# A change to a kernel

A Trainium2 kernel in raw Bass. Each change is traced through the code before it is run; then its result is given, and at the end why.

## The inputs

From the reference program:

~~~python
kernel_name = 'mk_seq_postln_d1_jaxref_r4_d93ed7'
~~~

The reference program's inputs, by name, type and shape:

~~~text
L0_attn_x: float32 [2, 2048, 256]
L0_attn_w_dw: float32 [256, 3]
L0_attn_w_pw: float32 [256, 256]
L0_attn_w_qkv: float32 [768, 256]
L0_attn_w_o: float32 [256, 256]
L0_attn_w_gate: float32 [256, 256]
L0_attn_b_gate: float32 [256]
L0_attn_ln_g: float32 [256]
L0_attn_ln_b: float32 [256]
L0_attn_w_moe_gate: float32 [4, 256]
L0_attn_w1: float32 [4, 1024, 256]
L0_attn_b1: float32 [4, 1024]
L0_attn_w2: float32 [4, 256, 1024]
L0_attn_b2: float32 [4, 256]
L0_ffn_W_router: float32 [256, 8]
L0_ffn_b_router: float32 [8]
L0_ffn_W1: float32 [8, 256, 1024]
L0_ffn_b1: float32 [8, 1024]
L0_ffn_W2: float32 [8, 1024, 256]
L0_ffn_b2: float32 [8, 256]
~~~

## The kernel

This version passes the check below. Parts that the changes do not touch are left out, as marked.

~~~python
from contextlib import ExitStack
import numpy as np
import concourse.bass as bass
from concourse import mybir
ALU = mybir.AluOpType
ACT = mybir.ActivationFunctionType
AX = mybir.AxisListType
F32 = mybir.dt.float32
F16 = mybir.dt.float16
U32 = mybir.dt.uint32
I32 = mybir.dt.int32
P = 128
B, T, D = 2, 2048, 256
NTOK = B * T
KD = D // P
CH = P
NCH = NTOK // CH
BLK = 512
CPB = BLK // CH
NBLK = NTOK // BLK
BPB = T // BLK
H, DH = 16, 16
NP = 4 * H * DH
HE = DH + 1
E1, FF = 4, 1024
FC = FF // P
E2 = 8
W1C, W2C = KD * FF, FC * D
WC = W1C + W2C
TILE = 256
CAP = NTOK + 2 * TILE
LEAST = 2 * NTOK // TILE
MOST = LEAST + E2
SCALE = 256.0
INV = 1.0 / SCALE
NR = 8
NG = NCH // NR
EPS = 1e-5
PW, QKV, WO, WG, MG, RT = 0, 512, 2048, 2560, 3072, 3080
SMALL = 3096
# ... lines 41 to 45 left out
T_DVE = ["kS", "keep", "mask0", "mask1", "mask2", "mask3", "den", "rden", "attn", "kvt",
         "kvadd", "alo", "g2", "x3", "bn", "aggr", "h0", "hlo", "gmax", "ngmax", "rsum", "gw"]
T_ACT = ["qS", "qT", "ahi", "hhi", "gexp"]
T_PE = ["phit", "score", "av", "kv", "at", "wo", "ht", "lg"]
T_POOL = ["clear", "xres", "veps", "rstd", "hg", "hb"]
R_DVE = ["bn", "aggr", "x5", "xlo", "lg", "top", "dlt", "topi", "m1", "m2", "m12", "rank", "p1", "p2",
         "cnt", "idx", "pos"]
# ... lines 53 to 58 stand in the diff
        def sb(name, shape, dt=F32):
            return ctx.enter_context(nc.sbuf_tensor(name, shape, dt))
        def ps(name):
            return ctx.enter_context(nc.psum_tensor(name, [P, 512], F32))
        def sem(name):
            return ctx.enter_context(nc.semaphore(name))
        xg = nc.dram_tensor("expert_rows", [E2 * CAP, D], F32, kind="Internal")
        yg = nc.dram_tensor("expert_out", [(MOST + E2) * TILE, D], F32, kind="Internal")
        stage = sb("stage", [P, 2, W1C])
        small_hi, small_lo = sb("small_hi", [P, SMALL], F16), sb("small_lo", [P, SMALL], F16)
        w_hi, w_lo = sb("w_hi", [P, E1, WC], F16), sb("w_lo", [P, E1, WC], F16)
        wdw_s = sb("wdw_s", [P, KD * 3])
        rows_s = sb("rows_s", [P, 3 * D + E2])
# ... lines 72 to 81 left out
        MO = {}
        o = 0
        for name, n in (("ident", P), ("causal", P), ("block", H // 2 * HE), ("even", 1), ("odd", 1),
                        ("keep", NCH + 1), ("new", NCH + 1), ("iota8", E2), ("base", E2)):
            MO[name] = masks_s[:, o:o + n]
            o += n
        ident, causal = MO["ident"], MO["causal"]
# ... lines 89 to 95 stand in the diff
        xTb = sb("xTb", [P, 2, KD, BLK + 2])
        yT = sb("yT", [P, KD, CH])
        y_hi, y_lo = sb("y_hi", [P, KD, CH], F16), sb("y_lo", [P, KD, CH], F16)
        x2T = sb("x2T", [P, KD, CH + 1])
        x2_hi, x2_lo = sb("x2_hi", [P, KD, CH], F16), sb("x2_lo", [P, KD, CH], F16)
        dT, d_hi, d_lo = yT, y_hi, y_lo
        vext = sb("vext", [P, H, HE])
        x2tok = sb("x2tok", [P, D])
        gz, gt = sb("gz", [P, D]), sb("gt", [P, D])
        r1, r2, rq = sb("r1", [P, 2 * D]), sb("r2", [P, 2 * D]), sb("rq", [P, 2 * D])
        phm, phe = r1, r2
        phi = sb("phi", [P, 2 * D])
        qTs = r2[:, D:2 * D].rearrange("p (k n) -> p k n", k=KD)
        sm = sb("sm", [P, 4, 4, CH])
        parts = sm[:, :, :, :].rearrange("p a b n -> p (a b n)").bitcast(F16)
        qp, kp = (parts[:, n * NP:(n + 1) * NP].rearrange("p (h c d) -> p h c d", c=4, d=DH) for n in range(2))
        qS, kS = (parts[:, n * NP:(n + 1) * NP].rearrange("p (g n) -> p g n", n=CH) for n in (2, 3))
# ... lines 113 to 122 stand in the diff
        acc = sb("acc", [P, 2, CPB, D])
        s32 = sb("s32", [P, 2, BLK])
        h_hi, h_lo = sb("h_hi", [P, 4, BLK], F16), sb("h_lo", [P, 4, BLK], F16)
        pbn, pmv, prstd = sb("pbn", [P, 6]), sb("pmv", [P, 2]), sb("prstd", [P, 1])
        px_hi, px_lo = sb("px_hi", [P, KD, CH], F16), sb("px_lo", [P, KD, CH], F16)
        plg = sb("plg", [P, E2])
        top8 = sb("top8", [P, 8])
        topi = sb("topi", [P, 8], U32)
        m1, m2, m12 = sb("m1", [P, E2]), sb("m2", [P, E2]), sb("m12", [P, E2], F16)
        rank = sb("rank", [P, E2])
        count = sb("count", [P, E2])
        junk = sb("junk", [P, 2, E2])
        posf, pos = sb("posf", [P, 2]), sb("pos", [P, NCH, 2])
        idx, idx8 = sb("idx", [P, 2], U32), sb("idx8", [P, NR, 2], U32)
        cf, ci, ct = sb("cf", [P, E2]), sb("ci", [P, E2], I32), sb("ct", [P, E2], I32)
# ... lines 138 to 143 stand in the diff
        u_hi, u_lo = (t[:, :, :].rearrange("p a (b n) -> p (a b) n", n=TILE) for t in (h_hi, h_lo))
        shift = junk[:, 0, :]
        move, moved = (g2[:, n * 2 * NCH:(n + 1) * 2 * NCH].rearrange("p (c a) -> p c a", a=2) for n in range(2))
        posy = g2[:, 4 * NCH:6 * NCH].rearrange("p (c a) -> p c a", a=2).bitcast(U32)
        dlt, wexp, wone = sb("dlt", [P, NCH]), *(kvt[:, 1, n * NCH:(n + 1) * NCH] for n in range(2))
        wt = sb("wt", [P, 2, NCH])
        rows8 = w_hi[:, :, :].rearrange("p e c -> p (e c)").bitcast(F32)[:, 0:NR * 2 * D]\
            .rearrange("p (r n d) -> p r n d", r=NR, n=2)
        fin = w_lo[:, :, :].rearrange("p e c -> p (e c)").bitcast(F32)[:, 0:2 * NR * D]\
# ... lines 153 to 159 stand in the diff
        U = [A[1], A[2], A[3], Hb[0]]
        l_const, l_x, l_xT = sem("l_const"), sem("l_x"), sem("l_xT")
        l_stage = [sem(f"l_stage{i}") for i in range(2)]
        whi_done = sem("whi_done")
        passed = sem("passed")
        stage_used = sem("stage_used")
        small_split = sem("small_split")
        wch = sem("wch")
        w_ready = sem("w_ready")
        cst = sem("cst")
        b2_act, b2_dve = sem("b2_act"), sem("b2_dve")
        fdve, fact, fpe = sem("fdve"), sem("fact"), sem("fpe")
        tdve, tact, tpe, tpool = sem("tdve"), sem("tact"), sem("tpe"), sem("tpool")
# ... lines 173 to 178 stand in the diff
        u1_done, relu_done, uhi_done, ulo_done, u2_done, y_done, y_out = (
            sem(n) for n in ("u1_done", "relu_done", "uhi_done", "ulo_done", "u2_done", "y_done", "y_out"))
        wexp_done = sem("wexp_done")
        l_y = [sem(f"l_y{i}") for i in range(NR)]
        sum_done, stat_done, feps, frstd, normed = (
            sem(n) for n in ("sum_done", "stat_done", "feps", "frstd", "normed"))
        idx8_done, fin_out = sem("idx8_done"), [sem(f"fin_out{n}") for n in range(2)]
        def at(steps, q, name):
# ... lines 187 to 192 stand in the diff
                    wait(s, at(steps, q - 1, name)) if wait else eng.wait_ge(s, at(steps, q - 1, name))
        def pairs(ap):
            return ap.rearrange("p (g two) -> p g two", two=2)
        def cols(w, off, n):
            return w[:, off:off + KD * n].rearrange("p (k n) -> p k n", k=KD)
        block = ctx.enter_context(nc.Block())
        @block.sync
        def _(sp):
            for dst, src in ((masks_s[:, :], masks), (wdw_s[:, :], wdw), (rows_s[:, :], rows.partition_broadcast(P)),
                             (b1_s[:, :], moe1_b), (b1r_s[:, :], moe2_b), (b2_f, b2rows),
                             (rope_s[:, :, :, :], rope)):
                sp.dma_start(dst, src).then_inc(l_const, 16)
# ... lines 205 to 219 left out
            for n in range(2 * E1):
                sp.wait_ge(stage_used, n + 1)
                sp.dma_start(stage[:, n % 2, :], moe1[:, n * W1C:(n + 1) * W1C]).then_inc(l_stage[n % 2], 16)
                if n < NBLK - 1:
                    load_x(n + 1)
            sp.wait_ge(cst, 4)
            for e in range(E2):
                sp.dma_start(xg[e * CAP:e * CAP + TILE, :].rearrange("(s p) d -> p s d", p=P),
                             zeros[:, :].unsqueeze(1).broadcast_to([P, TILE // P, D])).then_inc(z_done, 16)
            for n in range(2):
                sp.wait_ge(stage_used, 2 * E1 + n + 1)
                sp.dma_start(stage[:, n % 2, :], moe2[0, :, n * W1C:(n + 1) * W1C]).then_inc(l_stage[n % 2], 16)
# ... lines 232 to 259 stand in the diff
                sp.wait_ge(normed, (i + 1) * NR)
                sp.dma_start(out[i * NR * P:(i + 1) * NR * P, :].rearrange("(r p) d -> p r d", p=P), fin[:, i % 2, :, :])\
                  .then_inc(fin_out[i % 2], 16)
            for n in range(2):
                sp.wait_ge(fin_out[n], 16 * (NG // 2))
        @block.tensor
        def _(pe):
            pe.sem_inc(rpe, len(R_PE))
            pe.sem_inc(xt_done, 1)
            pe.sem_inc(u2_done, 1)
            mm = nc.tensor.matmul
            def three(outp, wl, xl, first=True, last=True):
                n = len(wl[0])
                for k in range(n):
                    for i, (a, b) in enumerate(((0, 0), (0, 1), (1, 0))):
                        ins = mm(outp, wl[a][k], xl[b][k], start=first and k == 0 and i == 0,
                                 stop=last and k == n - 1 and i == 2, skip_group_check=True)
                return ins
            def ks(t, off=0, n=None):
                return [t[:, k, off:off + n] if n else t[:, k, :] for k in range(KD)]
            def front_pw(q):
                pe.wait_ge(fdve, at(F_DVE, q, "ylo"))
                before_chunk(pe, q, (tdve, T_DVE, "kvt"))
                for eh in range(KD):
                    ins = three(A[1][:, eh * P:(eh + 1) * P],
# ... lines 285 to 287 left out
            def front_qkv(q):
# ... lines 289 to 297 left out
                for k in range(KD):
                    ins = nc.tensor.transpose(A[0][:, D + k * P:D + (k + 1) * P], x2T[:, k, 1:CH + 1], ident)
                ins.then_inc(fpe, 1)
            def phit(q):
# ... lines 302 to 307 left out
                for n in range(KD):
                    ins = nc.tensor.transpose(A[3][:, n * P:(n + 1) * P], phi[:, n * P:(n + 1) * P], ident)
                ins.then_inc(tpe, 1)
            def score(q):
                pe.wait_ge(tact, at(T_ACT, q, "qT"))
                pe.wait_ge(tdve, at(T_DVE, q, "kS"))
                for h in range(H):
                    bank, o, r = (h % 2) * 2 + h // 8, (h % 8) // 2 * CH, (h % 2) * 64
                    ins = mm(A[bank][:, o:o + CH], kS[r:r + 3 * DH, h // 2, :], qS[r:r + 3 * DH, h // 2, :],
                             start=True, stop=True, skip_group_check=True)
                ins.then_inc(tpe, 1)
            def av(q, between):
                pe.wait_ge(tdve, at(T_DVE, q, "mask3"))
                for half in range(KD):
# ... lines 322 to 324 left out
                    for h8 in range(H // 2):
                        if between and h8 in (1, 4, 7):
                            next(between)
                        ins = mm(A[0][:, o + h8 * HE:o + (h8 + 1) * HE], sm[:, (h8 % 2) * 2 + half, h8 // 2, :],
                                 vext[:, half * H // 2 + h8, :], start=False, stop=True, skip_group_check=True)
                ins.then_inc(tpe, 1)
                for half in range(KD):
                    ins = mm(A[1][:, half * H // 2 * HE:(half + 1) * H // 2 * HE], phi[:, D + half * P:D + (half + 1) * P],
                             vext[:, half * H // 2:(half + 1) * H // 2, :], start=True, stop=True, skip_group_check=True)
                ins.then_inc(tpe, 1)
            def at_(q):
                pe.wait_ge(tdve, at(T_DVE, q, "attn"))
                for k in range(KD):
                    ins = nc.tensor.transpose(A[2][:, k * P:(k + 1) * P], attn[:, k * P:(k + 1) * P], ident)
# ... lines 339 to 343 left out
            def ht(q):
                pe.wait_ge(tpool, at(T_POOL, q, "hb"))
                for k in range(KD):
                    ins = nc.tensor.transpose(A[3][:, D + k * P:D + (k + 1) * P], h0[:, k * P:(k + 1) * P], ident)
                ins.then_inc(tpe, 1)
            def lg(q, b, j):
# ... lines 350 to 353 left out
            def g1(b, n, i):
# ... lines 355 to 364 left out
                for k in range(KD):
                    for m, (a, x_) in enumerate(((0, 0), (0, 1), (1, 0))):
                        ins = mm(Hb[n % 2][:, :], ws[a][k], xs[x_][k], start=k == 0 and m == 0,
# ... lines 368 to 371 left out
            def g2_(n, i):
# ... lines 373 to 382 left out
                for t in range(CPB):
                    w = [t2[:, e, W1C + c * D:W1C + (c + 1) * D] for t2 in (w_hi, w_lo)]
                    ins = three(Yb[t // 2][:, (t % 2) * D:(t % 2 + 1) * D],
# ... lines 386 to 388 left out
            def post_xt(p):
                pe.wait_ge(rdve, at(R_DVE, p, "x5"))
                for k in range(KD):
                    ins = nc.tensor.transpose(A[0][:, k * P:(k + 1) * P], px5[:, k * P:(k + 1) * P], ident)
# ... lines 393 to 402 left out
            def step(b, i, j, ffn=True, att=True, post=True):
                q = (i + 1) * CPB + j
                p = (i - 1) * CPB + j
                for c in range(FC):
                    if att:
                        if c == 0: phit(q)
                        if c == 1: score(q)
                        if c == 2: av(q, g1(b, j * FC + c, i) if ffn else None)
                        if c == 3: at_(q); front_pw(q + 1)
                    if post:
                        if c == 3: post_xt(p)
                        if c == 4: post_rl(p)
                        if c == 5: post_rk(p)
                    if att:
                        if c == 5: front_qkv(q + 1)
                    if ffn and not (att and c == 2):
                        for _ in g1(b, j * FC + c, i):
                            pass
                    if att:
                        if c == 3: wo(q)
                        if c == 5: ht(q)
                        if c == 6: lg(q, b + 1, j)
                    if ffn:
                        n = j * FC + c - 2
                        if n >= 0:
                            g2_(n, i)
                        elif not (isinstance(i, int) and i == 0):
                            g2_(n + E1 * FC, i - 1)
            pe.wait_ge(small_split, 4)
            pe.wait_ge(cst, 9)
# ... lines 433 to 439 left out
            with pe.Fori(0, (NBLK - 2) // 2) as i:
                for b in (1, 2):
                    for j in range(CPB):
                        step(b, 2 * i + b, j)
            pe.wait_ge(fact, at(F_ACT, NCH, "gt"))
            for j in range(CPB):
# ... lines 446 to 453 stand in the diff
                    pe.wait_ge(xtlo_done, g)
                for s in range(2):
                    for k in range(KD):
                        ins = nc.tensor.transpose(A[0][:, k * TILE + s * P:k * TILE + (s + 1) * P],
                                                  xin[:, s, k * P:(k + 1) * P], ident)
                ins.then_inc(xt_done, 1)
            transposes(0)
            with pe.Fori(0, E2 // 2) as ep:
                for s in range(2):
# ... lines 463 to 466 left out
                    pe.sem_inc(passed, 1)
                    with pe.Fori(0, nt) as t:
# ... lines 469 to 471 left out
                        for n in range(FC + 4):
# ... lines 473 to 480 left out
                            if n >= 4:
# ... lines 482 to 490 left out
                                for r in range(2):
                                    ins = three(Yb[0][:, r * D:(r + 1) * D],
                                                [[u_hi[:, c, r * P:(r + 1) * P]], [u_lo[:, c, r * P:(r + 1) * P]]], w,
                                                first=False, last=c == FC - 1)
                        ins.then_inc(u2_done, 1)
        @block.vector
        def _(dve):
# ... lines 498 to 501 left out
            def split_lo(out_, in_, hi, scale=1.0):
                return V.scalar_tensor_tensor(out=out_, in0=in_, scalar=scale, in1=hi, op0=ALU.mult, op1=ALU.subtract)
            def front_conv(q, b, j, i):
                xt = xTb[:, b % 2]
# ... lines 506 to 519 left out
            def front_x2(q, b, j):
                xt = xTb[:, b % 2]
# ... lines 522 to 570 left out
            def tail_mask(q):
                dve.wait_ge(tpe, at(T_PE, q, "score"))
                for j in range(4):
                    V.tensor_tensor(sm[:, j, :, :], A[j][:, :].rearrange("p (m n) -> p m n", m=4),
                                    causal.unsqueeze(1).broadcast_to([P, 4, CH]), ALU.mult).then_inc(tdve, 1)
            def tail_attn(q):
                o = A[0][:, 0:H * HE].rearrange("p (h e) -> p h e", e=HE)
                dve.wait_ge(tpe, at(T_PE, q, "av"))
                V.tensor_scalar(den[:, :].unsqueeze(2), o[:, :, DH:HE], 1e-6, None, ALU.add).then_inc(tdve, 1)
                dve.wait_ge(tdve, at(T_DVE, q, "den"))
                V.reciprocal(rden[:, :], den[:, :]).then_inc(tdve, 1)
                dve.wait_ge(tdve, at(T_DVE, q, "rden"))
                V.tensor_tensor(attn[:, :].rearrange("p (h d) -> p h d", d=DH), o[:, :, 0:DH],
                                rden[:, :].unsqueeze(2).broadcast_to([P, H, DH]), ALU.mult).then_inc(tdve, 1)
                dve.wait_ge(tpe, at(T_PE, q, "kv"))
                V.tensor_tensor(kvt[:, :, :], A[1][:, 0:H * HE].rearrange("p (k n) -> p k n", k=KD),
                                MO["block"].unsqueeze(1).broadcast_to([P, KD, H // 2 * HE]), ALU.mult).then_inc(tdve, 1)
                dve.wait_ge(tdve, at(T_DVE, q, "kvt"))
# ... lines 589 to 595 stand in the diff
                dve.sem_inc(passed, 1)
                V.bn_aggr(mv_[:, :], bn_[:, :]).then_inc(sem_, 1)
            def tail_x3(q):
                dve.wait_ge(tpe, at(T_PE, q, "wo"))
                V.scalar_tensor_tensor(out=g2[:, :], in0=gt[:, :], scalar=1.0, in1=A[3][:, 0:D],
                                       op0=ALU.add, op1=ALU.mult).then_inc(tdve, 1)
                dve.wait_ge(tdve, at(T_DVE, q, "g2"))
                V.scalar_tensor_tensor(out=x3[:, :], in0=g2[:, :], scalar=0.5 * INV, in1=x2tok[:, :],
                                       op0=ALU.mult, op1=ALU.add).then_inc(tdve, 1)
                dve.wait_ge(tdve, at(T_DVE, q, "x3"))
                norm(tdve, T_DVE, q, bn, mv, x3[:, :], ("bn",))
            def tail_h0(q):
                dve.wait_ge(tpool, at(T_POOL, q, "rstd"))
                V.tensor_scalar(h0[:, :], x3[:, :], mv[:, 0:1], rstd[:, 0:1], ALU.subtract, ALU.mult).then_inc(tdve, 1)
# ... lines 610 to 666 left out
                V.tensor_scalar(m1[:, :], MO["iota8"], topi[:, 0:1], None, ALU.is_equal).then_inc(rdve, 1)
                V.tensor_scalar(m2[:, :], MO["iota8"], topi[:, 1:2], None, ALU.is_equal).then_inc(rdve, 1)
# ... lines 669 to 681 left out
            def step(b, i, j, ffn=True, att=True, post=True, w_split=False):
# ... lines 683 to 685 left out
                for c in range(FC):
# ... lines 687 to 728 left out
                            front_conv(q + 2, b + 1 + (j >= CPB - 2), (j + 2) % CPB, i + 1 + (j >= CPB - 2))
                        if c == 7: tail_gate(q, b + 1, j)
                    if w_split:
                        if c == 1: split_half_lo(2 * j)
                        if c == 4: split_half_lo(2 * j + 1)
                    if ffn and c not in (0, 3, FC - 1):
                        hlo(j * FC + c, i)
# ... lines 736 to 742 stand in the diff
            V.memset(parts, 0.0).then_inc(cst, 1)
            dve.wait_ge(l_const, 16 * 7)
            V.tensor_tensor(before[:, :], causal, ident, ALU.subtract).then_inc(cst, 1)
            V.tensor_copy(count[:, :], MO["base"]).then_inc(cst, 1)
            V.tensor_copy(ident16[:, :], ident).then_inc(cst, 1)
            dve.wait_ge(cst, 9)
# ... lines 749 to 755 left out
            split_lo(b2_l, b2_f[:, 0:nb], b2_h, SCALE).then_inc(b2_dve, 1)
# ... lines 757 to 772 left out
            dve.wait_ge(z_done, 16 * E2)
            with dve.Fori(0, (NBLK - 2) // 2) as i:
                for b in (1, 2):
                    for j in range(CPB):
                        step(b, 2 * i + b, j)
            for j in range(CPB):
                step(NBLK - 1, NBLK - 1, j, att=False)
# ... lines 780 to 792 stand in the diff
            link(V.tensor_scalar(ct[:, :], ci[:, :], TILE.bit_length() - 1, None, ALU.arith_shift_right))
            link(V.tensor_copy(ctf[:, :], ct[:, :]))
            link(V.tensor_scalar(tabf[:, 0:E2], ctf[:, :], 1.0, None, ALU.max))
            link(V.memset(cf[:, :], 0.0))
            link(V.tensor_tensor_scan(cum[:, :], tabf[:, 0:E2], cf[:, :], 0.0, ALU.add, ALU.add))
# ... lines 798 to 803 stand in the diff
            for e in range(1, E2):
                link(V.tensor_tensor(cf[:, 0:1], shift[:, e:e + 1], shift[:, e - 1:e], ALU.subtract))
# ... lines 806 to 814 stand in the diff
                    .then_inc(xtlo_done, 1)
            dve.wait_ge(tab_ready, 1)
            tile_lo(0)
            with dve.Fori(0, E2) as e:
                nt = dve.value_load(tab[0:1, bass.ds(e, 1)], min_val=1, max_val=NTOK // TILE)
                tb = dve.value_load(tab[0:1, bass.ds(e + E2, 1)], min_val=0, max_val=MOST)
                with dve.Fori(0, nt) as t:
                    g = dve.snap(tb + t)
                    for c in range(FC):
                        dve.wait_ge(uhi_done, g * FC + c + 1)
                        V.tensor_tensor(u_lo[:, c, :], u32t[:, c % 4, :], u_hi[:, c, :], ALU.subtract).then_inc(ulo_done, 1)
# ... lines 826 to 859 left out
        def _(act):
# ... lines 861 to 863 left out
            def copy(out_, in_, scale=1.0):
                return S.activation(out_, in_, ACT.Copy, scale=scale)
# ... lines 866 to 884 left out
            def front_hi(q):
                act.wait_ge(fdve, at(F_DVE, q, "phi"))
                for n, to in enumerate((qp[:, :, 0:2, :], kp[:, :, 0:3:2, :])):
                    copy(to, phi[:, n * D:(n + 1) * D].rearrange("p (h d) -> p h d", d=DH).unsqueeze(2)
                         .broadcast_to([P, H, 2, DH])).then_inc(fact, 1)
            def tail_T(q):
                act.wait_ge(tpe, at(T_PE, q, "phit"))
                copy(qS, A[1][:, :].bitcast(F16).rearrange("p (g n) -> p g n", n=CH)).then_inc(tact, 1)
# ... lines 893 to 899 stand in the diff
                     A[3][:, D:2 * D].rearrange("p (k n) -> p k n", k=KD)).then_inc(tact, 1)
            def tail_gexp(q):
                act.wait_ge(tdve, at(T_DVE, q, "ngmax"))
                S.activation(ge[:, :], A[3][:, 0:E1], ACT.Exp, bias=gn[:, 0:1], scale=INV, accum_out=gs[:, 0:1])\
                    .then_inc(tact, 1)
            def silu(n, i):
# ... lines 906 to 910 left out
                S.activation(s32[:, n % 2, :], Hb[n % 2][:, :], ACT.Silu, bias=b1_s[:, e * FC + c:e * FC + c + 1],
                             scale=INV).then_inc(silu_done, 1)
# ... lines 913 to 919 left out
            def step(b, i, j, ffn=True, att=True, post=True, w_split=False):
                q = (i + 1) * CPB + j
                for c in range(FC):
                    if att:
                        if c == 0: tail_T(q)
                        if c == 3: tail_ahi(q); front_x2(q + 1)
                        if c == 5: front_evac(q + 1)
                        if c == 6: tail_hhi(q, b + 1, j); front_exp(q + 1); tail_gexp(q); front_gt(q + 1); front_hi(q + 1)
                    if post and c == 3:
                        post_xhi((i - 1) * CPB + j)
                    if ffn and c == 0:
                        if j > 0:
                            silu(j * FC - 1, i)
                        elif not (isinstance(i, int) and i == 0):
                            silu(E1 * FC - 1, i - 1)
                    if ffn and c < FC - 1:
                        silu(j * FC + c, i)
                    if att:
                        if c == 7: front_yhi(q + 2)
                    if w_split:
                        if c == 1: split_half_hi(2 * j)
                        if c == 4: split_half_hi(2 * j + 1)
# ... lines 942 to 965 left out
            for j in range(CPB):
                step(0, 0, j, post=False)
            with act.Fori(0, (NBLK - 2) // 2) as i:
                for b in (1, 2):
                    for j in range(CPB):
                        step(b, 2 * i + b, j)
# ... lines 972 to 980 stand in the diff
                if not (isinstance(g, int) and g == 0):
                    act.wait_ge(u1_done, g * FC)
                copy(xt_hi[:, :, :], A[0][:, :].rearrange("p (k n) -> p k n", k=KD)).then_inc(xthi_done, 1)
            act.wait_ge(tab_ready, 1)
            tile_hi(0)
            with act.Fori(0, E2) as e:
# ... lines 987 to 1007 left out
        def _(pool):
            pool.sem_inc(rpool, len(R_POOL))
            G = nc.gpsimd
            def wait(s, value):
                pool.wait_ge(s, value)
                pool.sem_inc(passed, 1)
            def split(src, hi, lo, waits):
# ... lines 1015 to 1017 left out
                G.tensor_copy(hi, src).then_inc(wch, 1)
                wait(wch, k + 2)
                G.tensor_tensor(lo, src, hi, ALU.subtract).then_inc(wch, 1)
                wait(wch, k + 3)
                pool.sem_inc(stage_used, 1)
                pool.sem_inc(w_ready, 1)
            def tail(q, b, j):
                wait(tpe, at(T_PE, q, "av"))
                G.memset(parts[:, 0:2 * NP].rearrange("p (h c d) -> p h c d", c=4, d=DH)[:, :, 3, :], 0.0)\
                    .then_inc(tpool, 1)
                wait(tdve, at(T_DVE, q, "x3"))
                G.tensor_tensor(acc[:, b % 2, j, :], xall[:, bass.ds(q, 1), :].rearrange("p a d -> p (a d)"), x3[:, :],
                                ALU.add).then_inc(tpool, 1)
# ... lines 1031 to 1037 stand in the diff
                G.tensor_tensor(h0[:, :], h0[:, :], rows_s[:, 2 * D:3 * D], ALU.add).then_inc(tpool, 1)
            def post_rstd(p):
# ... lines 1040 to 1046 stand in the diff
            def post_scatter(p):
                wait(rdve, at(R_DVE, p, "idx"))
                for n in range(2):
                    G.indirect_dma_start(xg[:, :], bass.IndirectOffsetOnAxis(idx[:, n:n + 1], 0), px5[:, :], None)\
                        .then_inc(scat, 16)
                wait(scat, 32 * (p + 1))
                pool.sem_inc(rpool, 1)
            def step(b, i, j, ffn=True, att=True, post=True):
                if post:
                    post_rstd((i - 1) * CPB + j)
                    post_keep((i - 1) * CPB + j)
                if att:
                    if j == 0:
                        wait(l_x, 16 * (i + 2))
                    tail((i + 1) * CPB + j, b + 1, j)
                if post:
                    post_scatter((i - 1) * CPB + j)
            def split_half(n):
                wait(l_stage[n % 2], 16 * (n // 2 + 2))
                hi, lo = (w[:, 0, (n % 2) * W1C:(n % 2 + 1) * W1C] for w in (e_hi, e_lo))
                split(stage[:, n % 2, :], hi, lo, n)
            for n in range(2):
                wait(small_split, 2 * (n + 1))
                pool.sem_inc(stage_used, 1)
            wait(cst, 2)
            for j in range(CPB):
                step(-1, -1, j, ffn=False, post=False)
                for n in range(2):
                    wait(w_ready, 2 * j + n + 1)
                    pool.sem_inc(stage_used, 1)
            for j in range(CPB):
                step(0, 0, j, post=False)
            wait(z_done, 16 * E2)
            with pool.Fori(0, (NBLK - 2) // 2) as i:
                for b in (1, 2):
                    for j in range(CPB):
# ... lines 1083 to 1093 stand in the diff
                    e = 2 * ep + s
                    tb = pool.value_load(tab[0:1, bass.ds(e + E2, 1)], min_val=0, max_val=MOST)
                    wait(u2_done, tb + 1)
                    if s == 0:
                        wait(g2_done, NBLK * E1 * FC)
                    for n in range(2):
                        wait(l_stage[n], 16 * (E1 + 3 + e))
                        split(stage[:, n, :], *(w[:, 1 - s, n * W1C:(n + 1) * W1C] for w in (e_hi, e_lo)),
# ... lines 1102 to 1108 stand in the diff
                        wait(l_y[r], 32 * i)
                G.tensor_copy(idx8[:, :, :], posy[:, i * NR:(i + 1) * NR, :]).then_inc(idx8_done, 1)
                wait(idx8_done, i + 1)
                for r in range(NR):
                    if i:
                        wait(sum_done, 2 * ((i - 1) * NR + r + 1))
                    for n in range(2):
                        G.indirect_dma_start(rows8[:, r, n, :], None, yg[0:MOST * TILE, :],
# ... lines 1117 to 1124 stand in the diff
    at, ff = "L0_attn_", "L0_ffn_"
    x = f[at + "x"]
    xpad = np.concatenate([np.zeros((B, 2, D), x.dtype), x], axis=1)
    xT = np.ascontiguousarray(xpad.transpose(2, 0, 1).reshape(KD, P, B, T + 2).transpose(1, 0, 2, 3))
    small = np.concatenate([part(f[at + n].T) for n in ("w_pw", "w_qkv", "w_o", "w_gate", "w_moe_gate")]
                           + [part(f[ff + "W_router"])], axis=1)
    wdw = f[at + "w_dw"].reshape(KD, P, 3).transpose(1, 0, 2).reshape(P, -1)
# ... lines 1132 to 1136 left out
    moe2 = np.stack([np.concatenate([part(f[ff + "W1"][e]),
# ... lines 1138 to 1169 left out
~~~

## The check

Each version is built for the chip and then run in the instruction-level simulator with its race detector on. The run must end, and the outputs must be finite and agree with the reference within bounds. A version can fail by a data race, a semaphore race, a deadlock, NaN or inf, wrong values, a read of memory that it has not written, or a refusal by the build. The simulator fills memory that was never written with NaN and refuses most reads of bytes that still belong to an earlier tile. The race detector takes semaphore waits and drains, with what follows from them, as order. Queue order serves between TensorE's matmuls and transposes, except in the row-tile case below; on another engine it does not order a compute instruction's write after an earlier compute instruction's read, whatever the distance. It also counts as data races, when nothing orders them, two engines on one PSUM bank and 32-partition quadrant, reads included; two matmuls from different row tiles of one tiling mode into one bank and quadrant; and two Pool instructions in which different Q7 cores both read or both write the same 16 partitions, the cores being counted from each operand's start partition. A wait on an engine's compute instruction covers its earlier compute instructions. Most reads of SBUF or PSUM bytes last written under another tensor's name are refused, padding included.

## Change 1, to the kernel above

~~~diff
--- before.py
+++ after.py
@@ -53,6 +53,10 @@
 R_ACT = ["xhi"]
 R_PE = ["xt", "rl", "rk"]
 R_POOL = ["veps", "rstd", "keepx", "sent"]
+L_DVE = ["bn", "aggr", "x5", "xlo0", "xlo1", "lg", "top", "dlt", "topi", "m", "m12", "rank", "pos4", "cnt", "idx", "pos"]
+L_ACT = ["xhi0", "xhi1"]
+L_PE = ["xt", "rl", "rk"]
+L_POOL = ["veps", "rstd"]
 def build(nc, x, xT, small, wdw, rows, moe1, moe1_b, moe2, moe2_b, b2rows, rope, masks, out):
     nc.disable_value_cache = True
     with ExitStack() as ctx:
@@ -89,7 +93,8 @@
         ident16 = sb("ident16", [P, P], F16)
         before = sb("before", [P, P], F16)
         ones = sb("ones", [P, P], F16)
-        mhalf = sb("mhalf", [P, 1])
+        mhalves = sb("mhalves", [P, NR])
+        mhalf = mhalves[:, 0:1]
         px5 = sb("px5", [P, D])
         zeros = px5
         xall = sb("xall", [P, NCH, D])
@@ -113,10 +118,10 @@
         state, kvt = sb("state", [P, KD, H // 2 * HE]), sb("kvt", [P, KD, H // 2 * HE])
         den, rden = sb("den", [P, H]), sb("rden", [P, H])
         attn = rq[:, 0:D]
-        a_hi, a_lo = sb("a_hi", [P, KD, CH], F16), sb("a_lo", [P, KD, CH], F16)
         g2, x3 = gz, sb("x3", [P, D])
         bn, mv, rstd = sb("bn", [P, 6]), sb("mv", [P, 2]), sb("rstd", [P, 1])
         h0 = sb("h0", [P, D])
+        a_hi, a_lo = (h0[:, n * P:(n + 1) * P].bitcast(F16).rearrange("p (k n) -> p k n", k=KD) for n in range(2))
         hT_hi, hT_lo = sb("hT_hi", [P, 2, KD, BLK], F16), sb("hT_lo", [P, 2, KD, BLK], F16)
         gm, gn, ge, gs, gr = sb("gm", [P, 1]), sb("gn", [P, 1]), sb("ge", [P, E1]), sb("gs", [P, 1]), sb("gr", [P, 1])
         gw = sb("gw", [P, 2, CPB, E1])
@@ -138,6 +143,16 @@
         ctf, cum = sb("ctf", [P, E2]), sb("cum", [P, E2])
         tabf = sb("tabf", [P, 3 * E2 + 1])
         tab = sb("tab", [P, 3 * E2 + 1], I32)
+        p_last = NCH - CPB
+        o4 = [0]
+        def cut4(n):
+            o4[0] += CPB * n
+            return r1[:, o4[0] - CPB * n:o4[0]].rearrange("p (j n) -> p j n", n=n)
+        bn4, mv4, rstd4, lg4, top4, topi4 = cut4(6), cut4(2), cut4(1), cut4(E2), cut4(8), cut4(8).bitcast(U32)
+        m4, rank4, junk4, pos4, idx4 = [cut4(E2), cut4(E2)], cut4(E2), [cut4(E2), cut4(E2)], cut4(2), cut4(2).bitcast(U32)
+        m12_4 = cut4(E2 // 2).bitcast(F16)
+        xhi4, xlo4 = (parts[:, n * CPB * D:(n + 1) * CPB * D].rearrange("p (j k n) -> p j k n", j=CPB, k=KD)
+                      for n in range(2))
         xin, ysb = acc[:, 0, 0:2, :], acc[:, 1, 0:2, :]
         xt_hi, xt_lo = hT_hi[:, 0, :, 0:TILE], hT_lo[:, 0, :, 0:TILE]
         u32t = s32[:, :, :].rearrange("p a (b n) -> p (a b) n", n=TILE)
@@ -153,7 +168,6 @@
             .rearrange("p (g r d) -> p g r d", g=2, r=NR)
         fbn, fmv = sb("fbn", [P, NR, 6]), sb("fmv", [P, NR, 2])
         fve, frs = sb("fve", [P, NR]), sb("frs", [P, NR])
-        mhalf8 = kvt[:, 0, 0:NR]
         A = [ps(f"A{i}") for i in range(4)]
         Hb = [ps(f"H{i}") for i in range(2)]
         Yb = [ps(f"Y{i}") for i in range(2)]
@@ -173,6 +187,7 @@
         rdve, ract, rpe, rpool = sem("rdve"), sem("ract"), sem("rpe"), sem("rpool")
         g1_done, silu_done, hhi_done, hlo_done, g2_done, comb_done = (
             sem(n) for n in ("g1_done", "silu_done", "hhi_done", "hlo_done", "g2_done", "comb_done"))
+        ldve, lact, lpe, lpool = sem("ldve"), sem("lact"), sem("lpe"), sem("lpool")
         z_done, scat, tail_done = sem("z_done"), sem("scat"), sem("tail_done")
         cnt_chain, tab_ready = sem("cnt_chain"), sem("tab_ready")
         l_xin, xt_done, xthi_done, xtlo_done = sem("l_xin"), sem("xt_done"), sem("xthi_done"), sem("xtlo_done")
@@ -187,6 +202,8 @@
             if steps in (R_DVE, R_ACT, R_PE, R_POOL):
                 q = q + 1
             return q * len(steps) + (steps.index(name) + 1)
+        def last(steps, name):
+            return steps.index(name) + 1
         def before_chunk(eng, q, *waits, wait=None):
             for s, steps, name in waits:
                 if not (isinstance(q, int) and q == 0):
@@ -232,28 +249,38 @@
             for n in range(2, NBLK + 1):
                 sp.wait_ge(fdve, at(F_DVE, CPB * (n - 2) + CPB - 1, "x2"))
                 load_xT(n)
+            def load_expert(e, x_):
+                for n in range(2):
+                    sp.wait_ge(stage_used, 2 * E1 + 2 * x_ + n + 1)
+                    sp.dma_start(stage[:, n, :], moe2[bass.ds(e, 1), :, n * W1C:(n + 1) * W1C]
+                                 .rearrange("a p c -> p (a c)")).then_inc(l_stage[n], 16)
+            def end_list(e):
+                first = sp.value_load(tab[0:1, bass.ds(2 * E2 + e, 1)], min_val=0, max_val=E2 * CAP - TILE)
+                sp.dma_start(xg[bass.ds(first, TILE), :].rearrange("(s p) d -> p s d", p=P),
+                             zeros[:, :].unsqueeze(1).broadcast_to([P, TILE // P, D])).then_inc(tail_done, 16)
+            load_expert(1, 1)
             sp.wait_ge(tab_ready, 1)
             sp.wait_ge(z_done, 16 * E2)
-            for e in range(E2):
-                first = sp.value_load(tab[0:1, 2 * E2 + e:2 * E2 + e + 1], min_val=e * CAP, max_val=e * CAP + NTOK)
-                sp.dma_start(xg[bass.ds(first, TILE), :].rearrange("(s p) d -> p s d", p=P),
-                             zeros[:, :].unsqueeze(1).broadcast_to([P, TILE // P, D])).then_inc(tail_done, 16)
-            ng = sp.value_load(tab[0:1, 3 * E2:3 * E2 + 1], min_val=LEAST, max_val=MOST)
-            sp.dma_start(yg[bass.ds(ng * TILE, E2 * TILE), :].rearrange("(s p) d -> p s d", p=P),
-                         zeros[:, :].unsqueeze(1).broadcast_to([P, E2 * TILE // P, D])).then_inc(tail_done, 16)
-            sp.wait_ge(tail_done, 16 * (E2 + 1))
+            end_list(0)
             sp.wait_ge(scat, 32 * NCH)
-            with sp.Fori(0, E2) as e:
+            def expert(e, more):
                 nt = sp.value_load(tab[0:1, bass.ds(e, 1)], min_val=1, max_val=NTOK // TILE)
                 tb = sp.value_load(tab[0:1, bass.ds(e + E2, 1)], min_val=0, max_val=MOST)
-                for n in range(2):
-                    sp.wait_ge(stage_used, 2 * E1 + 3 + n + 2 * e)
-                    sp.dma_start(stage[:, n, :], moe2[bass.ds((e + 1) % E2, 1), :, n * W1C:(n + 1) * W1C]
-                                 .rearrange("a p c -> p (a c)")).then_inc(l_stage[n], 16)
+                sp.wait_ge(tail_done, 16 * (e + 1))
+                if more:
+                    end_list(e + 1)
                 with sp.Fori(0, nt) as t:
                     sp.wait_ge(xt_done, tb + t + 1)
                     sp.dma_start(xin[:, :, :], xg[bass.ds(e * CAP + t * TILE, TILE), :]
                                  .rearrange("(s p) d -> p s d", p=P)).then_inc(l_xin, 16)
+                if more:
+                    load_expert((e + 2) % E2, e + 2)
+            with sp.Fori(0, E2 - 1) as e:
+                expert(e, True)
+            expert(E2 - 1, False)
+            ng = sp.value_load(tab[0:1, 3 * E2:3 * E2 + 1], min_val=LEAST, max_val=MOST)
+            sp.dma_start(yg[bass.ds(ng * TILE, E2 * TILE), :].rearrange("(s p) d -> p s d", p=P),
+                         zeros[:, :].unsqueeze(1).broadcast_to([P, E2 * TILE // P, D])).then_inc(tail_done, 16)
             sp.wait_ge(xt_done, ng + 1)
             sp.dma_start(xin[:, :, :], xg[0:TILE, :].rearrange("(s p) d -> p s d", p=P)).then_inc(l_xin, 16)
             for i in range(NG):
@@ -446,8 +473,27 @@
                 step(NBLK - 1, NBLK - 1, j, att=False)
             for n in (2, 1):
                 g2_(E1 * FC - n, NBLK - 1)
-            for j in range(CPB):
-                step(NBLK, NBLK, j, ffn=False, att=False)
+            pe.wait_ge(ldve, last(L_DVE, "x5"))
+            for j in range(CPB):
+                for k in range(KD):
+                    ins = nc.tensor.transpose(A[j // 2][:, (j % 2) * D + k * P:(j % 2) * D + (k + 1) * P],
+                                              xall[:, p_last + j, k * P:(k + 1) * P], ident)
+            ins.then_inc(lpe, 1)
+            pe.wait_ge(ldve, last(L_DVE, "xlo1"))
+            for j in range(CPB):
+                ins = three(A[2][:, j * E2:(j + 1) * E2], [ks(xhi4[:, j]), ks(xlo4[:, j])],
+                            [ks(cols(small_hi, RT, E2)), ks(cols(small_lo, RT, E2))])
+            ins.then_inc(lpe, 1)
+            pe.wait_ge(ldve, last(L_DVE, "m12"))
+            for j in range(CPB):
+                mm(A[3][:, j * E2:(j + 1) * E2], before[:, :], m12_4[:, j, :], start=True, stop=j == 0, skip_group_check=True)
+                for jj in range(j):
+                    mm(A[3][:, j * E2:(j + 1) * E2], ones[:, :], m12_4[:, jj, :], start=False, stop=jj == j - 1,
+                       skip_group_check=True)
+            for jj in range(CPB):
+                ins = mm(A[3][:, CPB * E2:(CPB + 1) * E2], ones[:, :], m12_4[:, jj, :], start=jj == 0,
+                         stop=jj == CPB - 1, skip_group_check=True)
+            ins.then_inc(lpe, 1)
             def transposes(g):
                 pe.wait_ge(l_xin, 16 * (g + 1))
                 if not (isinstance(g, int) and g == 0):
@@ -589,7 +635,7 @@
                 V.tensor_tensor(state[:, :, :], state[:, :, :], kvt[:, :, :], ALU.add).then_inc(tdve, 1)
             def tail_alo(q):
                 dve.wait_ge(tact, at(T_ACT, q, "ahi"))
-                split_lo(a_lo[:, :, :], A[2][:, 0:D].rearrange("p (k n) -> p k n", k=KD), a_hi[:, :, :]).then_inc(tdve, 1)
+                split_lo(a_lo, A[2][:, 0:D].rearrange("p (k n) -> p k n", k=KD), a_hi).then_inc(tdve, 1)
             def norm(sem_, steps, q, bn_, mv_, src, names):
                 V.bn_stats(bn_[:, :], src).then_inc(sem_, 1)
                 dve.wait_ge(sem_, at(steps, q, names[0]))
@@ -736,7 +782,7 @@
             def row_chunk(q):
                 return q % (T // CH)
             V.memset(ones[:, :], 1.0).then_inc(cst, 1)
-            V.memset(mhalf[:, :], -0.5).then_inc(cst, 1)
+            V.memset(mhalves[:, :], -0.5).then_inc(cst, 1)
             V.memset(state[:, :, :], 0.0).then_inc(cst, 1)
             V.memset(zeros[:, :], 0.0).then_inc(cst, 1)
             V.memset(b2_row[:, :], 0.0).then_inc(cst, 1)
@@ -780,13 +826,63 @@
             hlo(E1 * FC - 1, NBLK - 1)
             comb(E1 - 1, NBLK - 1, NBLK - 1)
             for j in range(CPB):
-                step(NBLK, NBLK, j, ffn=False, att=False)
+                ins = V.bn_stats(bn4[:, j, :], acc[:, (NBLK - 1) % 2, j, :])
+            ins.then_inc(ldve, 1)
+            dve.wait_ge(ldve, last(L_DVE, "bn"))
+            dve.sem_inc(passed, 1)
+            for j in range(CPB):
+                ins = V.bn_aggr(mv4[:, j, :], bn4[:, j, :])
+            ins.then_inc(ldve, 1)
+            dve.wait_ge(lpool, last(L_POOL, "rstd"))
+            for j in range(CPB):
+                ins = V.tensor_scalar(xall[:, p_last + j, :], acc[:, (NBLK - 1) % 2, j, :], mv4[:, j, 0:1], rstd4[:, j, 0:1],
+                                      ALU.subtract, ALU.mult)
+            ins.then_inc(ldve, 1)
+            for n in range(2):
+                dve.wait_ge(lact, last(L_ACT, f"xhi{n}"))
+                split_lo(xlo4[:, 2 * n:2 * n + 2], A[n][:, :].rearrange("p (j k n) -> p j k n", j=2, k=KD),
+                         xhi4[:, 2 * n:2 * n + 2]).then_inc(ldve, 1)
+            dve.wait_ge(lpe, last(L_PE, "rl"))
+            V.scalar_tensor_tensor(out=lg4, in0=A[2][:, 0:CPB * E2].rearrange("p (j e) -> p j e", j=CPB), scalar=INV,
+                                   in1=rows_s[:, 3 * D:3 * D + E2].unsqueeze(1).broadcast_to([P, CPB, E2]),
+                                   op0=ALU.mult, op1=ALU.add).then_inc(ldve, 1)
+            dve.wait_ge(ldve, last(L_DVE, "lg"))
+            dve.sem_inc(passed, 1)
+            for j in range(CPB):
+                ins = V.max(top4[:, j, :], lg4[:, j, :])
+            ins.then_inc(ldve, 1)
+            dve.wait_ge(ldve, last(L_DVE, "top"))
+            dve.sem_inc(passed, 1)
+            V.tensor_tensor(dlt[:, p_last:NCH].unsqueeze(2), top4[:, :, 1:2], top4[:, :, 0:1], ALU.subtract).then_inc(ldve, 1)
+            for j in range(CPB):
+                ins = V.max_index(topi4[:, j, :], top4[:, j, :], lg4[:, j, :])
+            ins.then_inc(ldve, 1)
+            dve.wait_ge(ldve, last(L_DVE, "topi"))
+            for j in range(CPB):
+                for n in range(2):
+                    ins = V.tensor_scalar(m4[n][:, j, :], MO["iota8"], topi4[:, j, n:n + 1], None, ALU.is_equal)
+            ins.then_inc(ldve, 1)
+            dve.wait_ge(ldve, last(L_DVE, "m"))
+            V.tensor_tensor(m12_4, m4[0], m4[1], ALU.add).then_inc(ldve, 1)
+            dve.wait_ge(lpe, last(L_PE, "rk"))
+            V.tensor_tensor(rank4, A[3][:, 0:CPB * E2].rearrange("p (j e) -> p j e", j=CPB),
+                            count[:, :].unsqueeze(1).broadcast_to([P, CPB, E2]), ALU.add).then_inc(ldve, 1)
+            dve.wait_ge(ldve, last(L_DVE, "rank"))
+            for j in range(CPB):
+                for n in range(2):
+                    ins = V.tensor_tensor_reduce(junk4[n][:, j, :], m4[n][:, j, :], rank4[:, j, :], 1.0, 0.0, ALU.mult, ALU.add,
+                                                 pos4[:, j, n:n + 1])
+            ins.then_inc(ldve, 1)
+            V.tensor_tensor(count[:, :], count[:, :], A[3][:, CPB * E2:(CPB + 1) * E2], ALU.add).then_inc(ldve, 1)
+            dve.wait_ge(ldve, last(L_DVE, "pos4"))
+            V.tensor_copy(idx4, pos4).then_inc(ldve, 1)
+            V.tensor_copy(pos[:, p_last:NCH, :], pos4).then_inc(ldve, 1)
             chain = [0]
             def link(ins):
                 chain[0] += 1
                 ins.then_inc(cnt_chain, 1)
                 dve.wait_ge(cnt_chain, chain[0])
-            dve.wait_ge(rdve, at(R_DVE, NCH - 1, "pos"))
+            dve.wait_ge(ldve, last(L_DVE, "pos"))
             link(V.tensor_tensor(cf[:, :], count[:, :], MO["base"], ALU.subtract))
             link(V.tensor_scalar(cf[:, :], cf[:, :], float(TILE - 1), None, ALU.add))
             link(V.tensor_copy(ci[:, :], cf[:, :]))
@@ -798,6 +894,10 @@
             link(V.tensor_tensor(tabf[:, E2:2 * E2], cum[:, :], tabf[:, 0:E2], ALU.subtract))
             link(V.tensor_copy(tabf[:, 2 * E2:3 * E2], count[:, :]))
             link(V.tensor_copy(tabf[:, 3 * E2:3 * E2 + 1], cum[:, E2 - 1:E2]))
+            dve.wait_ge(rpool, at(R_POOL, NCH - CPB - 1, "sent"))
+            link(V.memset(zeros[:, :], 0.0))
+            link(V.tensor_copy(tab[:, :], tabf[:, :]))
+            dve.sem_inc(tab_ready, 1)
             link(V.tensor_scalar(shift[:, :], tabf[:, E2:2 * E2], float(TILE), None, ALU.mult))
             link(V.tensor_tensor(shift[:, :], shift[:, :], MO["base"], ALU.subtract))
             link(V.memset(move[:, :, :], 0.0))
@@ -806,9 +906,6 @@
                 link(V.tensor_scalar(moved[:, :, :], pos[:, :, :], float(e * CAP), cf[:, 0:1], ALU.is_ge, ALU.mult))
                 link(V.tensor_tensor(move[:, :, :], move[:, :, :], moved[:, :, :], ALU.add))
             link(V.tensor_tensor(posy[:, :, :], pos[:, :, :], move[:, :, :], ALU.add))
-            dve.wait_ge(rpool, at(R_POOL, NCH - 1, "sent"))
-            link(V.memset(zeros[:, :], 0.0))
-            V.tensor_copy(tab[:, :], tabf[:, :]).then_inc(tab_ready, 1)
             def tile_lo(g):
                 dve.wait_ge(xthi_done, g + 1)
                 split_lo(xt_lo[:, :, :], A[0][:, :].rearrange("p (k n) -> p k n", k=KD), xt_hi[:, :, :])\
@@ -893,7 +990,7 @@
                 copy(qTs[:, :, :], A[3][:, 0:D].rearrange("p (k n) -> p k n", k=KD)).then_inc(tact, 1)
             def tail_ahi(q):
                 act.wait_ge(tpe, at(T_PE, q, "at"))
-                copy(a_hi[:, :, :], A[2][:, 0:D].rearrange("p (k n) -> p k n", k=KD)).then_inc(tact, 1)
+                copy(a_hi, A[2][:, 0:D].rearrange("p (k n) -> p k n", k=KD)).then_inc(tact, 1)
             def tail_hhi(q, b, j):
                 act.wait_ge(tpe, at(T_PE, q, "ht"))
                 copy(hT_hi[:, b % 2, :, j * CH:(j + 1) * CH],
@@ -972,9 +1069,10 @@
             for j in range(CPB):
                 step(NBLK - 1, NBLK - 1, j, att=False)
             silu(E1 * FC - 1, NBLK - 1)
-            for j in range(CPB):
-                step(NBLK, NBLK, j, ffn=False, att=False)
-            act.wait_ge(rdve, at(R_DVE, NCH - 1, "dlt"))
+            act.wait_ge(lpe, last(L_PE, "xt"))
+            for n in range(2):
+                copy(xhi4[:, 2 * n:2 * n + 2], A[n][:, :].rearrange("p (j k n) -> p j k n", j=2, k=KD)).then_inc(lact, 1)
+            act.wait_ge(ldve, last(L_DVE, "dlt"))
             S.activation(wexp[:, :], dlt[:, :], ACT.Exp).then_inc(wexp_done, 1)
             def tile_hi(g):
                 act.wait_ge(xt_done, g + 2)
@@ -1031,7 +1129,7 @@
                 wait(tdve, at(T_DVE, q, "aggr"))
                 G.tensor_scalar(rstd[:, :], mv[:, 1:2], EPS, 1.0, ALU.add, ALU.mult).then_inc(tpool, 1)
                 wait(tpool, at(T_POOL, q, "veps"))
-                G.tensor_tensor(rstd[:, :], rstd[:, :], mhalf[:, :], ALU.pow).then_inc(tpool, 1)
+                G.tensor_tensor(rstd[:, :], rstd[:, :], mhalf, ALU.pow).then_inc(tpool, 1)
                 wait(tdve, at(T_DVE, q, "h0"))
                 G.tensor_tensor(h0[:, :], h0[:, :], rows_s[:, D:2 * D], ALU.mult).then_inc(tpool, 1)
                 wait(tpool, at(T_POOL, q, "hg"))
@@ -1040,7 +1138,7 @@
                 wait(rdve, at(R_DVE, p, "aggr"))
                 G.tensor_scalar(prstd[:, :], pmv[:, 1:2], EPS, 1.0, ALU.add, ALU.mult).then_inc(rpool, 1)
                 wait(rpool, at(R_POOL, p, "veps"))
-                G.tensor_tensor(prstd[:, :], prstd[:, :], mhalf[:, :], ALU.pow).then_inc(rpool, 1)
+                G.tensor_tensor(prstd[:, :], prstd[:, :], mhalf, ALU.pow).then_inc(rpool, 1)
             def post_keep(p):
                 wait(rdve, at(R_DVE, p, "x5"))
                 G.tensor_copy(xall[:, bass.ds(p, 1), :].rearrange("p a d -> p (a d)"), px5[:, :]).then_inc(rpool, 1)
@@ -1083,11 +1181,18 @@
                         step(b, 2 * i + b, j)
             for j in range(CPB):
                 step(NBLK - 1, NBLK - 1, j, att=False)
-                if j >= 2:
+                if j in (1, 2):
                     wait(g2_done, ((NBLK - 1) * E1 + 1) * FC)
-                    split_half(2 * E1 + j - 2)
-            for j in range(CPB):
-                step(NBLK, NBLK, j, ffn=False, att=False)
+                    split_half(2 * E1 + j - 1)
+            wait(ldve, last(L_DVE, "aggr"))
+            G.tensor_scalar(rstd4, mv4[:, :, 1:2], EPS, 1.0, ALU.add, ALU.mult).then_inc(lpool, 1)
+            wait(lpool, last(L_POOL, "veps"))
+            G.tensor_tensor(rstd4, rstd4, mhalves[:, 0:CPB].unsqueeze(2), ALU.pow).then_inc(lpool, 1)
+            wait(ldve, last(L_DVE, "idx"))
+            for j in range(CPB):
+                for n in range(2):
+                    G.indirect_dma_start(xg[:, :], bass.IndirectOffsetOnAxis(idx4[:, j, n:n + 1], 0), xall[:, p_last + j, :],
+                                         None).then_inc(scat, 16)
             wait(tab_ready, 1)
             with pool.Fori(0, E2 // 2) as ep:
                 for s in range(2):
@@ -1102,7 +1207,7 @@
                               2 * E1 + 2 + 2 * e + n)
             ng = pool.value_load(tab[0:1, 3 * E2:3 * E2 + 1], min_val=1, max_val=MOST)
             wait(y_out, 16 * (ng + 1))
-            G.memset(mhalf8, -0.5).then_inc(feps, 1)
+            wait(tail_done, 16 * (E2 + 1))
             for i in range(NG):
                 if i:
                     for r in range(NR):
@@ -1117,8 +1222,8 @@
                                              bass.IndirectOffsetOnAxis(idx8[:, r, n:n + 1], 0)).then_inc(l_y[r], 16)
                 wait(stat_done, 2 * NR * (i + 1))
                 G.tensor_scalar(fve[:, :], fmv[:, :, 1], EPS, 1.0, ALU.add, ALU.mult).then_inc(feps, 1)
-                wait(feps, i + 2)
-                G.tensor_tensor(frs[:, :], fve[:, :], mhalf8[:, :], ALU.pow).then_inc(frstd, 1)
+                wait(feps, i + 1)
+                G.tensor_tensor(frs[:, :], fve[:, :], mhalves[:, :], ALU.pow).then_inc(frstd, 1)
 def _layout(a):
     f = {k: np.ascontiguousarray(np.asarray(v)) for k, v in a.items()}
     part = lambda m: m.reshape(KD, P, -1).transpose(1, 0, 2).reshape(P, -1)
~~~

### Trace

1. The hunks in order.
   - New step lists L_DVE (16), L_ACT (2), L_PE (3), L_POOL (2).
   - `mhalf` becomes column 0 of `mhalves` [P,8].
   - `a_hi`/`a_lo` become F16 views of `h0`.
   - `cut4` carves `bn4`…`m12_4` out of `r1`; `xhi4`/`xlo4` come out of `parts` (`sm`).
   - `mhalf8` goes. Semaphores ldve, lact, lpe, lpool and the helper `last` arrive.
   - SP: expert 1 is loaded early, the ends of lists are zeroed one expert ahead, and the `yg` zeroing moves after the expert loop.
   - PE, DVE, ACT and Pool: the last block's four chunks are processed together, in banks A[0..3].
   - DVE: `tab_ready` moves before the `posy` chain.
   - Pool: `split_half` runs at j=1,2, there are eight scatters without waits, a wait on `tail_done` is added, and `feps` is renumbered.

2. `h0` views. `h0[:, n*P:(n+1)*P]` is 128 fp32 = 256 F16 = 2×128, so the shapes fit. Does ACT's `copy(a_hi, ...)` for q overwrite h0 of q-1 before `ht(q-1)` reads it? It waits `tpe "at"` of q, which PE issues after ht(q-1). `tail_h0` writes h0 after `tail_x3` has waited `tpe "wo"`, so PE has finished with a_hi/a_lo. DVE's own read of a_hi in `tail_alo` precedes "x3", on which DVE waits. The name stays `h0`. Closed by `dve.wait_ge(tpe, at(T_PE, q, "wo"))`.

3. `cut4` sizes per chunk: 6+2+1+8+8+8 = 33, then 16+8+16+2+2 = 44, then 4; the total is 81. Times 4 it is 324 of r1's 512 columns. `m12_4` is [P,4,4] fp32 seen as [P,4,8] F16, with a contiguous last dimension. Each piece is written before it is read: bn, aggr, veps, lg, top, topi, m, rank, pos4 in order. Earlier attention reads of r1 lie behind waits that DVE passes in the following block. `xhi4` takes F16 columns 0–1023 of parts and `xlo4` 1024–2047, out of 4096. PE's reads of `sm` and Pool's clear are likewise a whole block back.

4. ldve counts. Increments in code order: bn 1, aggr 2, x5 3, xlo0 4, xlo1 5, lg 6, top 7, dlt 8, topi 9, m 10, m12 11, rank 12, pos4 13, cnt 14, idx 15, pos 16. They match L_DVE. lact reaches 2, lpe 3 and lpool 2. The circular chain runs aggr → Pool rstd → x5 → PE xt → ACT xhi0/1 → DVE xlo0/1 → PE rl → lg … m12 → PE rk → rank. No wait points backwards, so no deadlock here.

5. PSUM. Transposes of chunks 0,1 go to A[0] and 2,3 to A[1]. DVE reads A[0] after xhi0 while ACT reads A[1]: different banks. PE writes A[2] only after xlo1, and A[3] after m12. In A[3] group j starts with `before` and, from j=1 on, finishes with `ones`, all before j+1's start clears the bank's bits. The PSUM page of the Trainium skill says this clearing harms only groups still open; none is. Closed by the sequential loop.

6. DVE hazards inside the new block. `count` is read by rank4, then written after a wait on "rank". `pos4` is waited before idx4 and pos. top4 and lg4 are waited before max_index. m4 is waited before m12. mv4 reaches x5 through Pool's wait on aggr and DVE's wait on rstd. All close.

7. Is the first `V.bn_stats(bn4[:, j, :], acc[:, (NBLK - 1) % 2, j, :])` ordered after `comb(E1 - 1, NBLK - 1, NBLK - 1)`, which presumably writes the same acc on DVE? No wait is printed between them. The VectorE page says that queue order does not make a same-engine read-after-write safe. The body of `comb` is left out, so whether it ends with a wait on comb_done cannot be seen, nor whether the removed step carried that wait. This stays open as a possible race.

8. xall. x5 overwrites xall[28..31]. Pool's last read was `xres` of chunk 31; `tail_h0` waits `tpool "rstd"`, later in Pool's list. PE's transposes and the scatters wait on x5 and idx. Closed.

9. zeros = px5. rpool at chunk 27's sent is 28·4+4 = 116; Pool gives 4 at the start and 28·4 = 112. Met. The last scatters read xall, not px5, so the earlier memset is safe. The tab copy is waited through `link`, then `dve.sem_inc(tab_ready, 1)`. Closed.

10. `posy` is now written after tab_ready, while Pool reads it into idx8. What orders them? Pool waits u2_done for each expert; PE's u2 needs u_lo from DVE, issued after the linked `posy`, and every nt is at least 1. Closed by `wait(u2_done, tb + 1)` at e=7, where tb is at least 7.

11. xg. `end_list(0)` is issued before `sp.wait_ge(scat, 32 * NCH)`, so it can run beside the eight scatters. It writes rows count₀ … count₀+255 of list 0; scatters write positions below each count, and list 1 begins at CAP = 4608 ≥ 4096+256. The bytes are disjoint. Only a detector that took the whole of `xg[:, :]` as the scatter's output would object; the two unwaited scatters per chunk in the passing code do not settle how it treats a plain DMA. The eight scatters name distinct rows. scat ends at 896+128 = 1024 = 32·32.

12. tail_done: one end in flight at a time. Expert e waits 16(e+1), then starts e+1. At e=7 it waits 128; the yg zeroing brings 144 = 16·9, which Pool awaits before gathering. first is at most 7·4608+4096 = 36352, below the bound 36608. Closed.

13. Stage loads. `load_expert(1, 1)` waits stage_used 11 and 12, met after split_half(8) and (9). l_stage[0] then has 7·16 = 112 = 16·(4+3+0), Pool's wait at e=0. At the end of expert 0, SP waits 13 and 14, which Pool's iteration 0 supplies after u2_done ≥ 1. In a middle trip e=3, Pool needs only the tiles of expert 2 finished, and tile tb₃ was loaded at t=0 of SP's expert 3, before SP's wait. The last trip e=6 loads index 0 for Pool's e=7. No cycle.

14. split_half at j=1 waits g2_done 232: expert 0 of block 7, which PE reaches at j=1, c=1 (n=7). PE needs no later Pool step for that. It closes, and n is still 8 then 9.

15. feps now counts from 1: `wait(feps, i + 1)`. mhalves is set early in DVE's start and its cst increment remains second, so Pool's `wait(cst, 2)` covers it. The operands of Pool's `rstd4`, `fve` and `frs` instructions are all SBUF, [P,4,1] or [P,8]. SBUF use falls by about 1 KiB.

16. Weighing. Nothing printed fails with certainty. The riskiest accesses are bn_stats on acc (step 7), whose ordering rests on unprinted comb lines, and end_list(0) beside the scatters (step 11), closed by disjoint rows. Either would be a data race. All counts, banks and aliases close, with the posy move closed by `wait(u2_done, tb + 1)`. The forecast is a pass, with a race as the main alternative.

Verdict before the run: it passes the check (chance of passing: 63 in 100).

### Result

The version failed with a data race.

~~~text
RaceCondition: Single-core race (core 0)
READ(acc) without proper synchronization with prior op WRITE(acc) which is DVE instruction #2371, but this READ is only synchronized with DVE instructions through #2370.
Prior Instruction I-16868 : DVE TensorScalarPtr wait:S[comb_done]>=124 out=[dt.float32@acc_set+1024:[[2048, 128], [1, 256]]] in=[dt.float32@Y0_set:[[512, 128], [1, 256]], dt.float32@gw_set+19:[[32, 128], [1, 1]], dt.float32@acc_set+1024:[[2048, 128], [1, 256]]] op0=AluOpType.mult reverse0=False op1=AluOpType.add reverse1=False apply_transpose=False is_tensor_scalar_addr=False is_scalar_tensor_tensor=True is_tensor_tensor_scan=False negate_second_output=False  update:S[comb_done]++1
Current Instruction I-16872 : DVE BNStats out=[dt.float32@r1_set:[[512, 128], [1, 6]]] in=[dt.float32@acc_set+1024:[[2048, 128], [1, 256]]] 
~~~

## Trying a fix

Step 7 left open exactly this. The write is `comb(E1 - 1, NBLK - 1, NBLK - 1)` on chunk 0, `acc_set+1024`, with `gw_set+19` as block parity 1, chunk 0, expert 3; the read is the first `V.bn_stats`. Its own wait, `comb_done` 124, is (7·4 + 3)·4, so four chunk updates end at 128, which DVE must await.

~~~diff
--- before.py
+++ after.py
@@ -826,4 +826,5 @@
             hlo(E1 * FC - 1, NBLK - 1)
             comb(E1 - 1, NBLK - 1, NBLK - 1)
+            dve.wait_ge(comb_done, NBLK * E1 * CPB)
             for j in range(CPB):
                 ins = V.bn_stats(bn4[:, j, :], acc[:, (NBLK - 1) % 2, j, :])
~~~

The wait for 8·4·4 = 128 covers all four last updates and every earlier DVE instruction, so the reads of `acc` and the writes into `r1` follow. If left-out lines of `comb` increment less often, the wait would deadlock; the 124 in the message speaks against that. Later reads of `count` and `pos` are covered by the `ldve` waits. The main remaining risk is `end_list(0)` beside the eight scatters, should they be judged by the whole of `xg`. Chance of passing: 72 in 100.

The patched version passed the check.

The run confirms that DVE lacked this wait and that `comb_done` reaches 128, which the try inferred from 124 and the left-out body of `comb`; it shows nothing of a chip, where it was not run. The patch cures the fault and keeps the whole change. It waits for all four adds at once, although chunk 0's read needs its own add alone. The pass tests the other hunks together, none of them alone.

## Why change 1 failed

The rule is the check's: on DVE only semaphore waits and drains give order, so a read that follows a write in the same queue still needs a wait. Before the change, the reads of these last sums came after `comb`, inside the removed `step(NBLK, NBLK, j, ffn=False, att=False)`, which likely carried that wait in its left-out lines.

On a chip, the VectorE page of the Trainium skill says that DRAIN does not make a same-engine read-after-write safe, with stale reads measured; one intervening DVE op removed it there. Three instruction ids lie between the named pair, likely the other chunks' adds, and the fourth chunk's add and read are separated by three `bn_stats`. Harm in this spacing is therefore unclear.

The trace in hindsight. Step 7 found the place and the pair, then left it open: "whether it ends with a wait on comb_done cannot be seen". Step 16 then forecast a pass. The printed hunk makes the fault likelier than that: `comb(...)` is followed directly by the `bn_stats` loop, and the removed `step` was what came after `comb` before. A wait guarding a read usually belongs to the consumer. Step 7 did ask "nor whether the removed step carried that wait" but did not press the question; no wait on `comb_done` is printed in the new block, although it waits explicitly for nearly every other hand-over. That open question should have set the forecast.

Step 4 checked the order among the new semaphores only, and says nothing of the entry to the block. Step 11's suspicion did not stop the patched version, which has the same `end_list(0)` and scatters.

To carry over. When a removed step was the reader of a buffer that an earlier helper fills on the same DVE, find the wait that the removed step carried and require it, or another wait or drain that covers the write, before the new first read, because queue order there does not serve.
